# A change to a kernel

A Trainium2 kernel in raw Bass. Each change is traced through the code before it is run; then its result is given, and at the end why.

## The inputs

The reference program's inputs, by name, type and shape:

~~~text
x: float32 [4, 256, 512]
ctx_4096: float32 [4, 1601, 512]
L0_xattn_Wq: float32 [512, 512]
L0_xattn_Wk: float32 [512, 128]
L0_xattn_Wv: float32 [512, 128]
L0_xattn_Wo: float32 [512, 512]
L0_ffn_gate_w: float32 [16, 512]
L0_ffn_u: float32 [896, 512]
L0_ffn_g: float32 [896, 512]
L0_ffn_d: float32 [512, 896]
~~~

## The kernel

This version passes the check below. Parts that the changes do not touch are left out, as marked.

~~~python
from contextlib import ExitStack
import concourse.bass as bass
from concourse import mybir
F32 = mybir.dt.float32
F32R = mybir.dt.float32r
U32 = mybir.dt.uint32
ACT = mybir.ActivationFunctionType
ALU = mybir.AluOpType
AX = mybir.AxisListType
P = 128
B, S, D = 4, 256, 512
SK = 1601
C = D // P
HEADS, KV, HD = 32, 8, 16
REP = HEADS // KV
# ... lines 16 to 24 left out
FOUR = 4
E, INTER = 16, 56
F = E * INTER
FC = F // P
EPS = 1e-5
CONSTS = 9
PARTS = ((0, 0), (0, 1), (1, 0))
ZROW, MROW = 64, 96
SROWS = MROW + 2
KB = 1024
AT_IDENT, AT_EPS, AT_NUMBERS = 0, KB // 2, KB // 2 + 64
AT_ATT = KB
AT_WO = 33 * KB
# ... lines 38 to 43 stand in the diff
AT_GATE = 181 * KB
AT_WO_PARTS = 185 * KB
AT_GATE_RAW = 201 * KB
AT_EXPAND = 204 * KB
# ... lines 48 to 52 left out
def k_base(nc):
    return (nc.sbuf_base + 63) // 64 * 64
def product(pe, out, lhsT, rhs, chunks, first=True, last=True, between=None):
    steps = [(p, q, c) for p, q in PARTS for c in chunks]
    for i, (p, q, c) in enumerate(steps):
        mm = pe.matmul(out, lhsT(p, c), rhs(q, c), start=first and i == 0,
                       stop=last and i == len(steps) - 1)
        if between and (i + 1) % len(chunks) == 0:
# ... lines 61 to 67 stand in the diff
            size *= n
        t = nc.alloc_sbuf_tensor_at(name, shape, dt, offset=base[0])
        base[0] += (size + 63) // 64 * 64
        return t
# ... lines 72 to 81 stand in the diff
    mean_var = sb("mean_var", [P, 8, 2], F32)
# ... lines 83 to 89 stand in the diff
    w_loaded = [sem(f"w_loaded{i}") for i in range(3)]
    w_ready = sem("w_ready")
    w_hi_done = sem("w_hi_done")
    id_zero = sem("id_zero")
    id_ready = sem("id_ready")
    tok_loaded = [sem(f"tok_loaded{i}") for i in range(2)]
# ... lines 96 to 101 left out
    turned = sem("turned")
    turn_hi = sem("turn_hi")
    turn_lo = sem("turn_lo")
    kq_ready = sem("kq_ready")
    kq_hi = sem("kq_hi")
    kq_lo = sem("kq_lo")
# ... lines 108 to 111 left out
    v_free = sem("v_free")
    consts = sem("consts")
# ... lines 114 to 116 left out
    def tiles(r):
        return 4 if r < 3 else 1
    def rows(r):
# ... lines 120 to 125 stand in the diff
        for u in range(2):
            sp.dma_start(tok[u][:], x_tok[512 * u:512 * u + 512, :].rearrange("(t p) d -> p t d", p=P)
                         ).then_inc(tok_loaded[u], 16)
# ... lines 129 to 132 left out
        def load(b, r):
            if isinstance(b, int) and b == 0 and r < 2:
                sp.wait_ge(turned, 4 * (r + 1))
            elif r < 2:
                sp.wait_ge(turned, first_tile(b - 1, r + 2) + tiles(r + 2))
            else:
                sp.wait_ge(turned, first_tile(b, r - 2) + 4)
            src = k.ctx[bass.ds(b, 1), 512 * r:512 * r + P * (tiles(r) - 1) + rows(r), :]
            sp.dma_start(tok[r % 2][0:rows(r), 0:tiles(r), :],
                         src.rearrange("o (t p) d -> p (o t) d", p=rows(r))).then_inc(tok_loaded[r % 2], 16)
        def store_k(b, r):
            sp.wait_ge(kq_lo, QU + 4 * b + r + 1)
            n = P * (tiles(r) - 1) + rows(r)
# ... lines 146 to 148 left out
        def store_q(u):
            for m in range(C):
                sp.wait_ge(kq_lo, 4 * u + m + 1)
# ... lines 152 to 155 left out
        load(0, 0)
        load(0, 1)
        store_q(0)
        load(0, 2)
        store_q(1)
        load(0, 3)
        store_k(0, 0)
        def batch(b):
            for r in range(4):
                load(b, r)
                if r < 3:
                    store_k(b - 1, r + 1)
            store_k(b, 0)
        with sp.Fori(1, B - 1) as b:
# ... lines 170 to 177 stand in the diff
        for r in range(1, 4):
            store_k(B - 1, r)
    def gpsimd(pool):
        nc.gpsimd.memset(k.ident[:], 0.0).then_inc(id_zero, 1)
        pool.wait_ge(id_zero, 1)
        nc.gpsimd.affine_select(out=k.ident[:], in_=k.ident[:], compare_op=ALU.not_equal, fill=1.0, base=0,
                                pattern=[[-1, P]], channel_multiplier=1).then_inc(id_ready, 1)
        for i, (lo, hi) in enumerate(((0, D), (D, D + P), (D + P, D + 2 * P))):
            pool.wait_ge(w_loaded[i], 16)
            nc.gpsimd.tensor_copy(w[0][:, :, lo:hi], wraw[:, :, lo:hi]).then_inc(w_hi_done, 1)
            pool.wait_ge(w_hi_done, i + 1)
# ... lines 189 to 195 stand in the diff
        for i in range(2):
            nc.gpsimd.memset(band[i][:], 0.5).then_inc(consts, 1)
        pool.wait_ge(consts, 4)
        for i in range(2):
            nc.gpsimd.affine_select(out=band[i][:], in_=band[i][:], compare_op=ALU.is_ge, fill=0.0,
                                    base=INTER * E * i, pattern=[[1, F]], channel_multiplier=-INTER
                                    ).then_inc(consts, 1)
            pool.wait_ge(consts, 5 + 2 * i)
            nc.gpsimd.affine_select(out=band[i][:], in_=band[i][:], compare_op=ALU.is_ge, fill=0.0,
                                    base=INTER - 1 - INTER * E * i, pattern=[[-1, F]], channel_multiplier=INTER
                                    ).then_inc(consts, 1)
            pool.wait_ge(consts, 6 + 2 * i)
        nc.gpsimd.tensor_tensor(k.expand[0:2 * E, :], band[0][:], band[1][:], ALU.add).then_inc(consts, 1)
    def tensor(pe):
        early = iter(range(UNITS))
        def row():
# ... lines 212 to 223 stand in the diff
                for c in range(C):
                    mm = pe.transpose(turn_bank[bank_no(r, j)][:, P * c:P * c + np_],
                                      tok[r % 2][0:np_, j, P * c:P * (c + 1)], k.ident[0:np_, 0:np_])
                mm.then_inc(turned, 1)
                if between and j % 2 == 1:
                    between()
        def turn_x(u):
            for j in range(4):
                t = 4 * u + j
                pe.wait_ge(ln_done, t + 1)
                if t >= 3:
                    pe.wait_ge(turn_lo, t - 2)
                for c in range(C):
                    mm = pe.transpose(turn_bank[t % 3][:, P * c:P * (c + 1)], tok[u][:, j, P * c:P * (c + 1)], k.ident[:])
                mm.then_inc(turned, 1)
        def q_of(u):
            pe.wait_ge(turn_lo, 4 * (u + 1))
            pe.wait_ge(w_ready, 1)
            for m in range(C):
                n = 4 * u + m
                if n >= 2:
# ... lines 245 to 256 stand in the diff
            pe.wait_ge(vt_copied, 4 * b + r + 1)
            pe.wait_ge(v_free, 4 * b + r + 1)
            for j in range(n):
                mm = pe.transpose(v_bank[0:np_, P * j:P * (j + 1)], vT[:, P * j:P * j + np_], k.ident[:])
            mm.then_inc(v_ready, 1)
        pe.wait_ge(id_ready, 1)
# ... lines 263 to 279 stand in the diff
        act.sem_inc(v_free, 1)
        def turn_part(slot, j, t, np_, bank):
            act.wait_ge(turned, t + 1)
            src = turn_bank[bank].rearrange("p (c n) -> p c n", c=C)[:, :, 0:np_]
            nc.scalar.activation(tokT[slot][0][:, :, P * j:P * j + np_], src, ACT.Copy).then_inc(turn_hi, 1)
# ... lines 285 to 296 stand in the diff
                n = 4 * u + m
                act.wait_ge(kq_ready, n + 1)
# ... lines 299 to 309 stand in the diff
            act.wait_ge(v_ready, 4 * b + r + 1)
            dst = k.v[0:np_, bass.ds(2 * b, 2), 4 * r:4 * r + n, :].rearrange("p h t d -> p t h d")
            src = v_bank[0:np_, 0:P * n].rearrange("p (t h d) -> p t h d", t=n, h=2)
            nc.scalar.activation(dst, src, ACT.Copy).then_inc(v_free, 1)
        act.wait_ge(eps_ready, 1)
        for u in range(2):
            act.wait_ge(var_ready, 4 * (u + 1))
            nc.scalar.activation(std[:, 4 * u:4 * u + 4], mean_var[:, 4 * u:4 * u + 4, 1], ACT.Sqrt,
                                 bias=k.eps[:]).then_inc(std_ready, 1)
# ... lines 319 to 334 stand in the diff
            dve.wait_ge(turn_hi, t + 1)
            src = turn_bank[bank].rearrange("p (c n) -> p c n", c=C)[:, :, 0:np_]
            hi, lo = (tokT[slot][p][:, :, P * j:P * j + np_] for p in range(2))
            nc.vector.tensor_tensor(lo, src, hi.bitcast(F32), ALU.subtract).then_inc(turn_lo, 1)
        early = iter(range(UNITS))
        def row():
# ... lines 341 to 348 stand in the diff
        def kq_part(n, slot, cols):
            dve.wait_ge(kq_hi, n + 1)
            nc.vector.tensor_tensor(out[slot][1][:, 0:cols], kq_bank[slot][:, 0:cols],
                                    out[slot][0][:, 0:cols].bitcast(F32), ALU.subtract).then_inc(kq_lo, 1)
# ... lines 353 to 359 stand in the diff
            dve.wait_ge(tok_loaded[u], 16)
            for j in range(4):
                nc.vector.bn_stats(stats[:, 4 * u + j, :], tok[u][:, j, :]).then_inc(stats_ready, 1)
# ... lines 363 to 368 left out
            for j in range(4):
                nc.vector.tensor_scalar(tok[u][:, j, :], tok[u][:, j, :], mean_var[:, 4 * u + j, 0:1],
                                        rstd[:, 4 * u + j:4 * u + j + 1], ALU.subtract, ALU.mult
                                        ).then_inc(ln_done, 1)
        for u in range(2):
# ... lines 374 to 391 stand in the diff
    k.all_stored, k.all_v, k.all_kq = 32 * (QU // 2 + 2 * B), 4 * B, QU + 4 * B
    return Programs(sync, gpsimd, tensor, scalar, vector)
def attend(nc, k):
    base = [k_base(nc) + AT_WORK]
    def sb(name, shape, dt):
        size = 4
        for n in shape[1:]:
            size *= n
        t = nc.alloc_sbuf_tensor_at(name, shape, dt, offset=base[0])
        base[0] += (size + 63) // 64 * 64
        return t
    def sem(name):
        return k.sem(name)
    ks, qs = [None] * FOUR, [None] * FOUR
    def operands(i):
        ks[i] = sb(f"ks{i}", [P, SK], F32R)
        qs[i] = sb(f"qs{i}", [P, QC], F32R)
    operands(0)
    piece_max = [sb(f"piece_max{i}", [P, UNITS], F32) for i in range(2)]
# ... lines 411 to 418 stand in the diff
    operands(3)
    vg = [sb(f"vg{i}", [P, TILES, 2 * HD], F32) for i in range(2)]
    probs = [sb(f"probs{i}", [P, QC], F32) for i in range(FOUR)]
    pv = [sb(f"pv{i}", [P, S], F32) for i in range(2)]
    sums = sb("sums", [P, FOUR * QC // P], F32)
    inv_sums = sb("inv_sums", [P, FOUR * QC // P], F32)
    inv = sb("inv", [P, 2, S], F32)
    att = sb("att", [P, 2, S], F32)
    tick = sb("tick", [P, 1], F32)
# ... lines 428 to 434 stand in the diff
    fixed_rows = sem("fixed_rows")
    loaded = [sem(f"qk_loaded{i}") for i in range(FOUR)]
    max_loaded = [sem(f"max_loaded{i}") for i in range(FOUR)]
# ... lines 438 to 441 left out
    scores_ready = sem("scores_ready")
# ... lines 443 to 448 left out
    inv_ready = sem("inv_ready")
    inv_stored = sem("inv_stored")
    inv_loaded = sem("inv_loaded")
# ... lines 452 to 458 stand in the diff
    TURNS = GROUPS // FOUR
# ... lines 460 to 465 stand in the diff
    def units(part):
        return range(UNITS * part // TILES, UNITS * (part + 1) // TILES)
    def row_steps(g, i, t, last):
# ... lines 469 to 477 left out
    def index(g, step, last=False):
        if step == "max":
            return (UNITS + 1) * (g + 1) + (2 if not last else -1)
        if isinstance(g, int) and g == 0:
            return step
# ... lines 483 to 489 stand in the diff
            for u in units(part):
                if u == 3:
                    do(0, 0, "max")
                do(1, 1, u)
    W_UNITS = 3 * FC + 1
    def raw_blocks(n):
        m = n % FC
        if n < 2 * FC:
            return [(k.g_raw, k.u_raw)[n // FC][:, m, P * c:P * (c + 1)] for c in range(C)]
        if n < 3 * FC:
            return [d_raw[:, c, P * m:P * (m + 1)] for c in range(C)]
        return [gate_raw[:, P * c:P * (c + 1)] for c in range(C)]
    def turned_home(n):
        m = n % FC
        if n < 2 * FC:
            return (k.gT_full, k.uT_full)[n // FC][:, :, P * m:P * (m + 1)]
        if n < 3 * FC:
            return k.dT_full[:, m, :].rearrange("p (c n) -> p c n", c=C)
        return k.gateT[0][:, :, 0:E]
    def width(n):
        return P if n < 3 * FC else E
    def turned_bank(n):
        return k.bank[:, n % 4, 0:C * width(n)]
    def turn_slots(last):
        return [divmod(s, TILES) for s in range(1, FOUR * TILES + (0 if last else 1))]
    def stage1_done(engine):
        engine.wait_ge(k.v_done, k.all_v)
        engine.wait_ge(k.v_free, k.all_v + 1)
        engine.wait_ge(k.kq_lo, k.all_kq)
        for i in range(2):
            engine.wait_ge(k.stored[i], k.all_stored)
    def fix_rows(pool, i):
        nc.gpsimd.memset(ks[i][ZROW:MROW, :].bitcast(F32), 0.0).then_inc(fixed_rows, 1)
        nc.gpsimd.memset(ks[i][MROW:SROWS, :].bitcast(F32), 1.0).then_inc(fixed_rows, 1)
        nc.gpsimd.memset(qs[i][ZROW:MROW, :].bitcast(F32), 0.0).then_inc(fixed_rows, 1)
        pool.wait_ge(fixed_rows, 3 * (i + 1))
# ... lines 526 to 532 stand in the diff
        for p in range(2):
            nc.gpsimd.memset(k.gateT[p][:, :, E:].bitcast(F32), 0.0).then_inc(fixed_rows, 1)
        def copy(h, i):
            for rows, t0, t1 in ((P, 0, TILES - 1), (LAST, TILES - 1, TILES)):
                src = k.v[0:rows, bass.ds(h + i // FOUR, 1), t0:t1, HD * (i % FOUR):HD * (i % FOUR + 1)]
                nc.gpsimd.tensor_copy(vg[i % 2][0:rows, t0:t1, 0:HD],
                                      src.rearrange("p o t d -> p (o t) d")).then_inc(v_ready, 1)
        def after():
            nc.gpsimd.tensor_tensor(tick[:], k.eps[:], k.eps[:], ALU.add)
        def divide(h):
# ... lines 543 to 550 left out
            after()
            nc.gpsimd.tensor_tensor(here[1], att[:], here[0].bitcast(F32), ALU.subtract).then_inc(att_lo, 1)
        pool.sem_inc(att_ready, 1)
        pool.sem_inc(att_lo, 1)
# ... lines 555 to 561 stand in the diff
                                ).then_inc(wo_lo, 1)
        def copy_next(h, i):
            pool.wait_ge(pv_done, TILES * (FOUR * h + i + 1))
            copy(h, i + 2)
# ... lines 566 to 576 left out
    def load(sp, h, i):
        g = FOUR * h + i
        for part in range(2):
            sp.dma_start(ks[i][2 * HD * part:2 * HD * (part + 1), :].bitcast(F32),
                         k.k_dram[part, bass.ds(HD * g, HD), :].partition_broadcast(2)
                         ).then_inc(loaded[i], 16)
            src = k.q_dram[part, bass.ds(REP * HD * g, REP * HD), :].rearrange("(h d) q -> d h q", h=REP)
            for row in (HD * part, HD * (part + 2)):
                sp.dma_start(qs[i][row:row + HD, :].bitcast(F32).rearrange("d (h q) -> d h q", h=REP),
                             src).then_inc(loaded[i], 16)
    def sync(sp):
        def put_max(g, i, last=False):
            sp.wait_ge(rows_free, index(g, "max", last) + 1 + 3)
            for n, src in enumerate((max_hi, max_lo)):
                row = MROW + n
                sp.dma_start(qs[i % FOUR][row:row + 1, :].bitcast(F32).rearrange("o (j q) -> o j q", j=NQ),
                             src[i % 2][:].bitcast(F32)).then_inc(max_loaded[i % FOUR], 16)
        def put_pv(h, i):
            sp.wait_ge(pv_free, FOUR * h + i + 2)
            for j in range(REP):
                row = 64 * (i % 2) + HD * j
                sp.dma_start(k.att[1][row:row + HD, bass.ds(2 * h + i // 2, 1), :].bitcast(F32)
# ... lines 599 to 609 left out
        def replicate(h):
            sp.wait_ge(inv_ready, h + 2)
            sp.wait_ge(att_ready, h + 1)
            sp.dma_start(k.inv_dram.rearrange("(a n) (b q) -> (a n b) q", a=2, b=8), inv_sums[:]
                         ).then_inc(inv_stored, 16)
            sp.wait_ge(inv_stored, 16 * (h + 1))
            for c in range(2):
# ... lines 617 to 623 stand in the diff
        load(sp, 0, 3)
        sp.dma_start(k.wo_raw[:], k.wo.rearrange("(c p) n -> p c n", p=P)).then_inc(wo_loaded, 16)
        put_max(0, 0)
        def group(h, i, first):
            put_max(FOUR * h + i + 1, i + 1)
            sp.wait_ge(scores_ready, TILES * (FOUR * h + i + 1))
            load(sp, h + 1, i)
# ... lines 631 to 650 left out
        replicate(TURNS - 1)
        sp.wait_ge(inv_loaded, 32 * TURNS)
    def rows_step_pe(pe, g, i, step, last=False):
# ... lines 654 to 668 stand in the diff
        pe.matmul(bank[:, 0:PIECE], qs[i % FOUR][0:MROW, P * j:P * (j + 1)],
                  ks[i % FOUR][0:MROW, STARTS[piece]:STARTS[piece] + PIECE],
                  start=True, stop=True).then_inc(rows_ready, 1)
    def tensor(pe):
        def rows_step(g, i, step, last=False):
            rows_step_pe(pe, g, i, step, last)
# ... lines 675 to 694 left out
        def slot(h, i, t, last):
            scores(h, i, t)
            for g, ii, step in row_steps(FOUR * h + i, i, t, last):
                rows_step(g, ii, step, last and ii == FOUR - 1)
            p_v(h, *divmod(TILES * i + t - 1, TILES))
        def turn_weights(n):
            for at, loaded_sem, count in ((0, k.gu_loaded, 32), (2 * FC, d_loaded, 16), (3 * FC, gate_loaded, 16)):
# ... lines 702 to 708 stand in the diff
            mm.then_inc(turned, 1)
        weights = iter(range(W_UNITS))
        def row_and_weights(g, i, step):
            n = next(weights, None)
# ... lines 713 to 725 stand in the diff
            rows_step(g, ii, step)
        with pe.Fori(0, TURNS - 1) as h:
            for i, t in turn_slots(False):
                slot(h, i, t, False)
        for i, t in turn_slots(True):
            slot(TURNS - 1, i, t, True)
        p_v(TURNS - 1, FOUR - 1, TILES - 1)
    def scalar(act):
        act.sem_inc(pv_free, 1)
# ... lines 735 to 744 stand in the diff
            nc.scalar.activation(probs[s % FOUR][0:keys(t), :], score_bank[s % 2][0:keys(t), :], ACT.Exp,
                                 scale=HD ** -0.5).then_inc(probs_ready, 1)
        def take_pv(h, i):
# ... lines 748 to 765 left out
    def rows_step_dve(dve, g, i, step, last=False):
        bank, n = bank_of(g, step), index(g, step, last)
        dve.wait_ge(rows_ready, n + 1)
        if step == "max":
            nc.vector.tensor_copy(max_hi[i % 2][:], bank[0:NQ, 0:P]).then_inc(max_split, 1)
            dve.wait_ge(max_split, g + 1)
            nc.vector.tensor_tensor(max_lo[i % 2][:], bank[0:NQ, 0:P], max_hi[i % 2][:].bitcast(F32),
                                    ALU.subtract).then_inc(rows_free, 1)
            return
        nc.vector.tensor_reduce(piece_max[i % 2][:, step:step + 1], bank[:, 0:PIECE], AX.X, ALU.max
                                ).then_inc(rows_free, 1)
        if step == UNITS - 1:
            dve.wait_ge(rows_free, n + 1 + 3)
            nc.vector.tensor_reduce(neg_max[i % 2][:], piece_max[i % 2][:].rearrange("p (j c) -> p j c", c=PIECES),
                                    AX.X, ALU.max, negate=True).then_inc(max_ready, 1)
# ... lines 781 to 793 stand in the diff
            for i, t in turn_slots(False):
                for g, ii, step in row_steps(FOUR * h + i, i, t, False):
                    rows_step(g, ii, step)
                if (i, t) == (0, 8):
                    invert(dve, h)
        for i, t in turn_slots(True):
            for g, ii, step in row_steps(FOUR * (TURNS - 1) + i, i, t, True):
                rows_step(g, ii, step, ii == FOUR - 1)
# ... lines 802 to 805 left out
        for i, (w, parts) in enumerate(((k.gT_full, k.gT), (k.uT_full, k.uT), (k.dT_full, k.dT))):
# ... lines 807 to 810 left out
            nc.vector.tensor_tensor(parts[1][:], w[:], parts[0][:].bitcast(F32), ALU.subtract).then_inc(w_lo, 1)
# ... lines 812 to 814 left out
    k.load, k.fix_rows, k.rows_step_pe, k.rows_step_dve, k.rows_free = load, fix_rows, rows_step_pe, rows_step_dve, rows_free
    k.invert_last = lambda dve: invert(dve, TURNS)
    return Programs(sync, gpsimd, tensor, scalar, vector)
def mix(nc, k):
    def sem(name):
        return k.sem(name)
# ... lines 821 to 823 left out
    def tiny(name, shape, dt=F32, where="small"):
# ... lines 825 to 827 left out
        t = k.at(name, shape, room[where], dt)
# ... lines 829 to 833 left out
    logits, top_logit = tiny("logits", [P, NT, E]), tiny("top_logit", [P, NT, 8])
    exps, total, inv_total = tiny("exps", [P, NT, E]), tiny("total", [P, NT]), tiny("inv_total", [P, NT])
    prob, top, top_at = tiny("prob", [P, NT, E]), tiny("top", [P, NT, 8]), tiny("top_at", [P, NT, 8], U32)
    two, inv_two = tiny("two", [P, NT]), tiny("inv_two", [P, NT])
    share, at_f = tiny("share", [P, NT, 2]), tiny("at_f", [P, NT, 2])
    w1, w2, w = (tiny(f"w_{n}", [P, NT, E], where="more") for n in ("first", "second", "both"))
    wparts = tiny("wparts", [P, NT, 2 * E], where="more")
    assert room["small"] <= AT_TURNED and room["more"] <= AT_EXPAND
    ltT = k.at("ltT", [E, B * S], AT_ATT)
    wo_bank = [k.bank[:, i, :] for i in range(T)]
    turn_bank = [k.bank[:, 2 + i, :] for i in range(2)]
    lt_bank = [k.bank[:, 4 + i, 0:S] for i in range(2)]
    logit_bank = k.bank[:, 3, 0:NT * E]
    wt_bank = k.bank[:, 6:8, :].rearrange("p b n -> p (b n)")
# ... lines 848 to 854 left out
    turned = sem("xn_turned")
    turn_hi, turn_lo = sem("xn_hi"), sem("xn_lo")
# ... lines 857 to 860 left out
    step = sem("router_step")
# ... lines 862 to 867 left out
    def tensor(pe):
        def project_out(t):
# ... lines 870 to 874 left out
            product(pe, wo_bank[t % 2], lambda p, c: k.att[p][:, C * b + c, col:col + P],
                    lambda p, c: k.wo_part[p][:, c, :], range(C)).then_inc(wo_ready, 1)
        def turn(t):
            pe.wait_ge(xn_ready, t + 1)
            if t >= 2:
                pe.wait_ge(turn_lo, t - 1)
            for c in range(C):
                mm = pe.transpose(turn_bank[t % 2][:, P * c:P * (c + 1)], xn[t % 2][:, P * c:P * (c + 1)],
                                  k.ident[:])
            mm.then_inc(turned, 1)
        def logits_of(b):
            pe.wait_ge(turn_lo, T * (b + 1))
# ... lines 887 to 891 left out
            product(pe, lt_bank[b % 2], lambda p, c: k.gateT[p][:, c, :],
                    lambda p, c: k.xnT[p][:, c, S * b:S * (b + 1)], range(C)).then_inc(lt_ready, 1)
# ... lines 894 to 903 left out
        for b in range(B):
            pe.wait_ge(lt_copied, b + 1)
            for t in range(T * b, T * (b + 1)):
                mm = pe.transpose(logit_bank[:, E * t:E * (t + 1)], ltT[:, P * t:P * (t + 1)], k.ident[0:E, 0:E])
# ... lines 908 to 912 left out
        for t in range(NT):
            mm = pe.transpose(wt_bank[0:2 * E, P * t:P * (t + 1)], wparts[:, t, :], k.ident[:])
        mm.then_inc(wt_turned, 1)
    def scalar(act):
# ... lines 917 to 920 left out
        for t in range(NT):
            if t + 1 < NT:
                std_of(t + 1)
            act.wait_ge(turned, t + 1)
            nc.scalar.activation(k.xnT[0][:, :, P * t:P * (t + 1)],
                                 turn_bank[t % 2].rearrange("p (c n) -> p c n", c=C), ACT.Copy
                                 ).then_inc(turn_hi, 1)
            b = t // T - 1
            if b >= 0 and t % T == 0:
                act.wait_ge(lt_ready, b + 1)
                nc.scalar.activation(ltT[:, S * b:S * (b + 1)], lt_bank[b % 2][0:E, :], ACT.Copy
# ... lines 932 to 934 left out
        nc.scalar.activation(ltT[:, S * b:S * (b + 1)], lt_bank[b % 2][0:E, :], ACT.Copy).then_inc(lt_copied, 1)
# ... lines 936 to 941 left out
        nc.scalar.activation(k.wT[0:2 * E, :], wt_bank[0:2 * E, :], ACT.Copy).then_inc(wt_ready, 1)
    def vector(dve):
        dve.wait_ge(k.x_loaded, 16)
        dve.wait_ge(k.consts, CONSTS)
# ... lines 946 to 955 left out
        def normalise(t):
# ... lines 957 to 959 left out
            if t >= 2:
                dve.wait_ge(turned, t - 1)
            V.tensor_scalar(xn[t % 2][:], k.res[:, t, :], mean_var[:, t, 0:1], rstd[:, t:t + 1], ALU.subtract,
                            ALU.mult).then_inc(xn_ready, 1)
        def split(t):
# ... lines 965 to 968 left out
            hi, lo = (k.xnT[p][:, :, P * t:P * (t + 1)] for p in range(2))
            V.tensor_tensor(lo, turn_bank[t % 2].rearrange("p (c n) -> p c n", c=C), hi.bitcast(F32),
                            ALU.subtract).then_inc(turn_lo, 1)
# ... lines 972 to 987 left out
        def over(column):
            return column.broadcast_to([P, NT, E])
# ... lines 990 to 993 left out
        V.tensor_tensor(logits[:], logits[:], over(top_logit[:, :, 0:1]), ALU.subtract).then_inc(less_top, 1)
# ... lines 995 to 1012 left out
        numbers = k.expert_no[:].unsqueeze(1).broadcast_to([P, NT, E])
# ... lines 1014 to 1021 left out
        mark(V.tensor_copy(wparts[:, :, 0:E].bitcast(F32R), w[:]))
        marked()
        V.tensor_tensor(wparts[:, :, E:], w[:], wparts[:, :, 0:E], ALU.subtract).then_inc(w_split, 1)
    k.wt_ready = wt_ready
    return Programs(None, gpsimd, tensor, scalar, vector)
def experts(nc, k):
    def sem(name):
        return k.sem(name)
    T = S // P
    h = [k.at(f"h_{n}", [P, FC, S], AT_ATT + 7 * KB * i, F32R) for i, n in enumerate(("hi", "lo"))]
    work = AT_ATT + 14 * KB
    BANK = (0, 1, 0, 1, 0, 1, 2)
    tanh = [k.at(f"tanh{i}", [P, S], work + KB * i) for i in range(3)]
    gated = k.at("gated", [P, S], work + 3 * KB)
    gated_up = k.at("gated_up", [P, S], work + 4 * KB)
    full = [k.at(f"h_full{i}", [P, S], work + KB * (5 + i)) for i in range(3)]
    gu_bank = [k.bank[:, i, :] for i in range(3)]
    share_bank = [k.bank[:, 3 + i, 0:S] for i in range(3)]
    down_bank = [k.bank[:, 6 + t, :] for t in range(T)]
# ... lines 1041 to 1051 left out
    def turn_slots():
        return [divmod(s, FC) for s in range(2, FC + 2)]
# ... lines 1054 to 1060 left out
    def gate_up(pe, b, m):
        for i, w in enumerate((k.gT, k.uT)):
            product(pe, gu_bank[BANK[m]][:, S * i:S * (i + 1)], lambda p, c: w[p][:, c, P * m:P * (m + 1)],
                    lambda p, c: k.xnT[p][:, c, bass.ds(S * b, S)], range(C))
    def tensor(pe):
        def first(b, m):
            n = FC * b + m
            if not isinstance(n, int) or n >= 2:
# ... lines 1069 to 1072 left out
        def second(b, m):
            pe.wait_ge(h_ready, FC * b + m + 1)
            if m == 0:
                pe.wait_ge(down_free, b + 1)
            for t in range(T):
                mm = product(pe, down_bank[t], lambda p, c: h[p][:, c, P * t:P * (t + 1)],
                             lambda p, c: k.dT[p][:, c, :], [m], first=m == 0, last=m == FC - 1)
            if m == FC - 1:
                mm.then_inc(down_ready, 1)
        pe.wait_ge(k.wt_ready, 1)
        pe.wait_ge(k.consts, CONSTS)
        first(0, 0)
        first(0, 1)
        with pe.Fori(0, B - 1) as b:
            for i, m in turn_slots():
                first(b + i, m)
                second(b, FC * i + m - 2)
        for i, m in turn_slots():
            if i == 0:
                first(B - 1, m)
            second(B - 1, FC * i + m - 2)
    def scalar(act):
        def gate(b, m):
            act.wait_ge(gu_ready, FC * b + m + 1)
            nc.scalar.activation(tanh[BANK[m]][:], gu_bank[BANK[m]][:, 0:S], ACT.Tanh, scale=0.5
                                 ).then_inc(tanh_ready, 1)
        def hi_part(b, m):
            act.wait_ge(full_ready, FC * b + m + 1)
# ... lines 1101 to 1104 left out
        with act.Fori(0, B - 1) as b:
            for i, m in turn_slots():
                gate(b + i, m)
                hi_part(b + (FC * i + m - 1) // FC, (m - 1) % FC)
        for m in range(2, FC):
            gate(B - 1, m)
            hi_part(B - 1, m - 1)
        hi_part(B - 1, FC - 1)
    def vector(dve):
        dve.sem_inc(down_free, 1)
        V = nc.vector
        def gate(b, m):
            n, i = FC * b + m, BANK[m]
# ... lines 1118 to 1124 left out
        def lo_part(b, m):
            dve.wait_ge(h_hi, FC * b + m + 1)
            V.tensor_tensor(h[1][:, m, :], full[BANK[m]][:], h[0][:, m, :].bitcast(F32), ALU.subtract
# ... lines 1128 to 1138 left out
        with dve.Fori(0, B - 1) as b:
            for i, m in turn_slots():
                gate(b + i, m)
                lo_part(b + (FC * i + m - 1) // FC, (m - 1) % FC)
            output(b)
        for m in range(2, FC):
            gate(B - 1, m)
            lo_part(B - 1, m - 1)
        lo_part(B - 1, FC - 1)
# ... lines 1148 to 1150 left out
def build(nc, x, ctx_4096, wq, wk, wv, wo, gate_w, u, g, d, y):
    with ExitStack() as ctx:
        k = Plan()
        k.x, k.ctx, k.wq, k.wk, k.wv, k.wo, k.gate_w, k.u, k.g, k.d, k.y = x, ctx_4096, wq, wk, wv, wo, gate_w, u, g, d, y
        psum = ctx.enter_context(nc.psum_tensor("psum", [P, 8, 512], F32))
        k.bank = psum
        fixed = k_base(nc)
        def at(name, shape, offset, dt=F32):
            return nc.alloc_sbuf_tensor_at(name, shape, dt, offset=fixed + offset)
        k.at = at
        k.ident = at("ident", [P, P], AT_IDENT)
        k.eps = at("eps", [P, 1], AT_EPS)
        k.expert_no = at("expert_no", [P, E], AT_NUMBERS)
        k.g_raw, k.u_raw = (at(f"{n}_raw", [P, FC, D], AT_ATT + 14 * KB * i) for i, n in enumerate(("g", "u")))
        k.att = [at(f"att_{n}", [P, B * C, S], AT_ATT + 16 * KB * i, F32R) for i, n in enumerate(("hi", "lo"))]
        k.wo_raw = at("wo_raw", [P, C, D], AT_WO)
        k.wo_part = [at(f"wo_{n}", [P, C, D], AT_WO_PARTS + 8 * KB * i, F32R) for i, n in enumerate(("hi", "lo"))]
        shapes = [P, C, F], [P, C, F], [P, FC, D]
        k.gT_full, k.uT_full, k.dT_full = (at(f"{n}T_full", shape, AT_TURNED + 14 * KB * i)
                                           for i, (n, shape) in enumerate(zip("gud", shapes)))
        k.gT, k.uT, k.dT = ([at(f"{n}T_{p}", shape, start + 14 * KB * i, F32R)
                             for p, start in (("hi", AT_V), ("lo", AT_TURNED))]
                            for i, (n, shape) in enumerate(zip("gud", shapes)))
        k.gateT = [at(f"gateT_{n}", [P, C, P], AT_GATE + 2 * KB * i, F32R) for i, n in enumerate(("hi", "lo"))]
        k.expand = at("expand", [P, F], AT_EXPAND, F32R)
        k.res = at("res", [P, B * S // P, D], AT_RES)
        k.xnT = [at(f"xnT_{n}", [P, C, B * S], AT_XN + 16 * KB * i, F32R) for i, n in enumerate(("hi", "lo"))]
        k.wT = at("wT", [P, B * S], AT_WT, F32R)
        k.v = at("v", [P, 2 * B, TILES, REP * HD], AT_V)
        k.k_dram = nc.dram_tensor("k_parts", [2, GROUPS * HD, SK], F32, kind="Internal").ap()
        k.q_dram = nc.dram_tensor("q_parts", [2, B * D, S], F32, kind="Internal").ap()
        k.sums_dram, k.inv_dram = (nc.dram_tensor(n, [FOUR * REP, S], F32, kind="Internal").ap()
                                   for n in ("sums", "inv_sums_dram"))
        k.sem = lambda name: ctx.enter_context(nc.semaphore(name))
# ... lines 1185 to 1189 left out
        def _(sp):
# ... lines 1191 to 1194 left out
        def _(pool):
# ... lines 1196 to 1199 left out
        def _(pe):
# ... lines 1201 to 1203 left out
        def _(act):
# ... lines 1205 to 1207 left out
        def _(dve):
# ... lines 1209 to 1213 left out
def kernel(**inputs):
# ... lines 1215 to 1224 left out
    for i, (shape, dtype) in enumerate(_OUTS):
# ... lines 1226 to 1231 left out
~~~

## The check

Each version is built for the chip and then run in the instruction-level simulator with its race detector on. The run must end, and the outputs must be finite and agree with the reference within bounds. A version can fail by a data race, a semaphore race, a deadlock, NaN or inf, wrong values, a read of memory that it has not written, or a refusal by the build. The simulator fills memory that was never written with NaN and refuses most reads of bytes that still belong to an earlier tile.

## Change 1, to the kernel above

~~~diff
--- before.py
+++ after.py
@@ -38,6 +38,7 @@
 AT_TURNED = 41 * KB
 AT_V = 83 * KB
 AT_WORK = 109 * KB
+AT_EARLY_END = AT_WORK + 23 * KB
 AT_RES = AT_WORK + 17 * KB
 AT_XN = AT_RES + 16 * KB
 AT_WT = AT_XN + 32 * KB
@@ -61,7 +62,7 @@
             between()
     return mm
 def project(nc, k):
-    base = [k_base(nc) + AT_WORK]
+    base = [k_base(nc) + AT_EARLY_END]
     def sb(name, shape, dt):
         size = 4
         for n in shape[1:]:
@@ -72,10 +73,10 @@
     def sem(name):
         return k.sem(name)
     wraw = sb("wraw", [P, C, D + 2 * P], F32)
-    base[0] += KB
     w = [sb(f"w{n}", [P, C, D + 2 * P], F32R) for n in ("hi", "lo")]
     tok = [sb(f"tok{i}", [P, 4, D], F32) for i in range(2)]
-    tokT = [[sb(f"tokT{n}{i}", [P, C, 4 * P], F32R) for n in ("hi", "lo")] for i in range(2)]
+    tokT = [[k.at(f"tokT{n}{i}", [P, C, 4 * P], AT_TURNED + 8 * KB * (2 * i + j), F32R)
+             for j, n in enumerate(("hi", "lo"))] for i in range(2)]
     out = [[sb(f"out{n}{i}", [P, 4 * P], F32R) for n in ("hi", "lo")] for i in range(2)]
     vT = k.at("vT", [P, 4 * P], AT_WO - 2 * KB)
     stats = sb("stats", [P, 8, 6], F32)
@@ -83,7 +84,7 @@
     std = sb("std", [P, 8], F32)
     rstd = sb("rstd", [P, 8], F32)
     assert base[0] - k_base(nc) <= AT_EXPAND
-    band = [k.at(f"band{i}", [2 * E, F], AT_TURNED + 4 * KB * i) for i in range(2)]
+    band = [k.at(f"band{i}", [2 * E, F], AT_TURNED + 32 * KB + 4 * KB * i) for i in range(2)]
     turn_bank = [k.bank[:, i, :] for i in range(3)]
     kq_bank = [k.bank[:, 4 + i, :] for i in range(2)]
     vt_bank, v_bank = k.bank[:, 6, :], k.bank[:, 7, :]
@@ -120,6 +121,9 @@
         return P if r < 3 else LAST
     def bank_no(r, j):
         return (4 * r + j) % 3
+    FIRST_TILES, LAST_TILE = range(3), range(3, 4)
+    def following(b, r):
+        return b + (r + 1) // 4, (r + 1) % 4
     def first_tile(b, r):
         return X_TILES + TILES * b + 4 * r
     def sync(sp):
@@ -170,8 +174,8 @@
             batch(b)
         for i in range(2):
             sp.wait_ge(stored[i], 32 * (QU // 2 + 2))
-        sp.wait_ge(w_ready, 3)
-        k.load(sp, 0, 0)
+        for i in range(2):
+            k.load(sp, 0, i)
         batch(B - 1)
         for raw, w_dram in ((k.g_raw, k.g), (k.u_raw, k.u)):
             sp.dma_start(raw[:], w_dram.rearrange("(m p) d -> p m d", p=P)).then_inc(k.gu_loaded, 16)
@@ -189,7 +193,8 @@
             nc.gpsimd.tensor_tensor(w[1][:, :, lo:hi], wraw[:, :, lo:hi], w[0][:, :, lo:hi].bitcast(F32),
                                     ALU.subtract).then_inc(w_ready, 1)
         pool.wait_ge(w_ready, 3)
-        k.fix_rows(pool, 0)
+        for i in range(2):
+            k.fix_rows(pool, i)
         nc.gpsimd.memset(k.expand[:].bitcast(F32), 0.0).then_inc(consts, 1)
         nc.gpsimd.iota(k.expert_no[:], [[1, E]], base=0, channel_multiplier=0,
                        allow_small_or_imprecise_dtypes=True).then_inc(consts, 1)
@@ -212,12 +217,13 @@
             step = next(early, None)
             if step is not None:
                 k.rows_step_pe(pe, 0, 0, step)
-        def turn_ctx(b, r, between=None):
-            pe.wait_ge(tok_loaded[r % 2], 16 * (2 + 2 * b + r // 2))
-            if r == 0:
-                pe.wait_ge(turn_lo, first_tile(b, 0))
+        def turn_ctx(b, r, some, between=None):
+            if some[0] == 0:
+                pe.wait_ge(tok_loaded[r % 2], 16 * (2 + 2 * b + r // 2))
+                if r == 0:
+                    pe.wait_ge(turn_lo, first_tile(b, 0))
             np_ = rows(r)
-            for j in range(tiles(r)):
+            for j in some[:tiles(r)]:
                 t = first_tile(b, r) + j
                 if j > 0 or r > 0:
                     pe.wait_ge(turn_lo, t - 2)
@@ -245,12 +251,16 @@
                     pe.wait_ge(kq_lo, n - 1)
                 product(pe, kq_bank[n % 2], lambda p, c: w[p][:, c, P * m:P * (m + 1)],
                         lambda p, c: tokT[u][p][:, c, :], range(C)).then_inc(kq_ready, 1)
-        def kv_of(b, r, between=None):
+        def unit(b, r, then, between=None):
+            if then:
+                turn_ctx(*then, FIRST_TILES, between)
             n, np_ = tiles(r), rows(r)
             pe.wait_ge(turn_lo, first_tile(b, r) + n)
             cols = P * (n - 1) + np_ + np_ % 2
             product(pe, vt_bank[:, 0:cols], lambda p, c: w[p][:, c, D + P:D + 2 * P],
                     lambda p, c: tokT[r % 2][p][:, c, 0:cols], range(C), between=between).then_inc(vt_ready, 1)
+            if then and then[1] < 3:
+                turn_ctx(*then, LAST_TILE, between)
             pe.wait_ge(kq_lo, QU + 4 * b + r - 1)
             product(pe, kq_bank[r % 2][:, 0:cols], lambda p, c: w[p][:, c, D:D + P],
                     lambda p, c: tokT[r % 2][p][:, c, 0:cols], range(C), between=between).then_inc(kq_ready, 1)
@@ -263,17 +273,14 @@
         turn_x(0)
         turn_x(1)
         q_of(0)
-        turn_ctx(0, 0)
+        turn_ctx(0, 0, range(4))
         q_of(1)
         pe.wait_ge(w_ready, 3)
         with pe.Fori(0, B - 1) as b:
             for r in range(4):
-                turn_ctx(b + (r + 1) // 4, (r + 1) % 4)
-                kv_of(b, r)
+                unit(b, r, following(b, r))
         for r in range(4):
-            if r < 3:
-                turn_ctx(B - 1, r + 1, row)
-            kv_of(B - 1, r, row)
+            unit(B - 1, r, following(B - 1, r) if r < 3 else None, row)
         for _ in range(UNITS):
             row()
     def scalar(act):
@@ -285,12 +292,12 @@
         def turn_x(u):
             for j in range(4):
                 turn_part(u, j, 4 * u + j, P, (4 * u + j) % 3)
-        def turn_ctx(b, r):
+        def turn_ctx(b, r, some):
             if isinstance(b, int) and b == 0 and r == 0:
                 act.wait_ge(kq_ready, 4)
-            else:
+            elif some[0] == 0:
                 act.wait_ge(kq_ready, QU + 4 * b + r - 1)
-            for j in range(tiles(r)):
+            for j in some[:tiles(r)]:
                 turn_part(r % 2, j, first_tile(b, r) + j, rows(r), bank_no(r, j))
         def q_of(u):
             for m in range(C):
@@ -299,11 +306,15 @@
                 if n >= 2:
                     act.wait_ge(stored[n % 2], 32 * (n // 2))
                 nc.scalar.activation(out[n % 2][0][:], kq_bank[n % 2], ACT.Copy).then_inc(kq_hi, 1)
-        def kv_of(b, r):
+        def unit(b, r, then):
+            if then:
+                turn_ctx(*then, FIRST_TILES)
             n, np_ = tiles(r), rows(r)
             cols = P * (n - 1) + np_
             act.wait_ge(vt_ready, 4 * b + r + 1)
             nc.scalar.activation(vT[:, 0:cols], vt_bank[:, 0:cols], ACT.Copy).then_inc(vt_copied, 1)
+            if then and then[1] < 3:
+                turn_ctx(*then, LAST_TILE)
             act.wait_ge(kq_ready, QU + 4 * b + r + 1)
             act.wait_ge(stored[r % 2], 32 * (QU // 2 + 2 * b + r // 2))
             nc.scalar.activation(out[r % 2][0][:, 0:cols], kq_bank[r % 2][:, 0:cols], ACT.Copy).then_inc(kq_hi, 1)
@@ -319,16 +330,13 @@
         turn_x(0)
         turn_x(1)
         q_of(0)
-        turn_ctx(0, 0)
+        turn_ctx(0, 0, range(4))
         q_of(1)
         with act.Fori(0, B - 1) as b:
             for r in range(4):
-                turn_ctx(b + (r + 1) // 4, (r + 1) % 4)
-                kv_of(b, r)
+                unit(b, r, following(b, r))
         for r in range(4):
-            if r < 3:
-                turn_ctx(B - 1, r + 1)
-            kv_of(B - 1, r)
+            unit(B - 1, r, following(B - 1, r) if r < 3 else None)
     def vector(dve):
         dve.sem_inc(k.rows_free, 3)
         def turn_part(slot, j, t, np_, bank):
@@ -341,8 +349,8 @@
             step = next(early, None)
             if step is not None:
                 k.rows_step_dve(dve, 0, 0, step)
-        def turn_ctx(b, r, between=None):
-            for j in range(tiles(r)):
+        def turn_ctx(b, r, some, between=None):
+            for j in some[:tiles(r)]:
                 turn_part(r % 2, j, first_tile(b, r) + j, rows(r), bank_no(r, j))
                 if between and j % 2 == 1:
                     between()
@@ -353,7 +361,13 @@
         def q_of(u):
             for m in range(C):
                 kq_part(4 * u + m, m % 2, 4 * P)
-        def kv_of(b, r):
+        def unit(b, r, then, between=None):
+            for some in (FIRST_TILES, LAST_TILE):
+                if then and (some[0] == 0 or then[1] < 3):
+                    turn_ctx(*then, some, between)
+                if between:
+                    for _ in PARTS:
+                        between()
             kq_part(QU + 4 * b + r, r % 2, P * (tiles(r) - 1) + rows(r))
         nc.vector.memset(k.eps[:], EPS).then_inc(eps_ready, 1)
         for u in range(2):
@@ -374,18 +388,13 @@
             for j in range(4):
                 turn_part(u, j, 4 * u + j, P, (4 * u + j) % 3)
         q_of(0)
-        turn_ctx(0, 0)
+        turn_ctx(0, 0, range(4))
         q_of(1)
         with dve.Fori(0, B - 1) as b:
             for r in range(4):
-                turn_ctx(b + (r + 1) // 4, (r + 1) % 4)
-                kv_of(b, r)
+                unit(b, r, following(b, r))
         for r in range(4):
-            if r < 3:
-                turn_ctx(B - 1, r + 1, row)
-            for _ in range(2 * len(PARTS)):
-                row()
-            kv_of(B - 1, r)
+            unit(B - 1, r, following(B - 1, r) if r < 3 else None, row)
         for _ in range(UNITS):
             row()
     k.consts, k.stored, k.v_free, k.kq_lo, k.v_done = consts, stored, v_free, kq_lo, v_ready
@@ -411,8 +420,8 @@
     neg_max = [sb(f"neg_max{i}", [P, NQ], F32) for i in range(2)]
     max_hi = [sb(f"max_hi{i}", [NQ, P], F32R) for i in range(2)]
     max_lo = [sb(f"max_lo{i}", [NQ, P], F32R) for i in range(2)]
-    assert base[0] - k_base(nc) <= AT_WORK + 13 * KB
     operands(1)
+    assert base[0] - k_base(nc) <= AT_EARLY_END
     assert base[0] - k_base(nc) >= AT_RES
     operands(2)
     assert base[0] - k_base(nc) >= AT_XN
@@ -428,7 +437,7 @@
     assert base[0] - k_base(nc) <= AT_GATE
     d_raw = k.at("d_raw", [P, C, F], AT_WO_PARTS)
     gate_raw = k.at("gate_raw", [E, D], AT_GATE_RAW)
-    early_bank = k.bank[:, 3, :]
+    early_bank = [k.bank[:, i, :] for i in (3, 0, 1, 2)]
     score_bank = [k.bank[:, 2 * i:2 * i + 2, :].rearrange("p b n -> p (b n)") for i in range(2)]
     pv_bank = k.bank[:, 4, 0:S]
     row_bank = [k.bank[:, 5 + i, :] for i in range(3)]
@@ -452,7 +461,7 @@
     att_ready, att_hi, att_lo = sem("att_ready"), sem("att_hi"), sem("att_lo")
     d_loaded, gate_loaded, wo_loaded = sem("d_loaded"), sem("gate_loaded"), sem("wo_loaded")
     turned = sem("w_turned")
-    copied = sem("w_copied")
+    copied = [sem(f"w_copied{i}") for i in range(2)]
     gate_lo = sem("gate_lo")
     wo_hi, wo_lo = sem("wo_hi"), sem("wo_lo")
     w_hi, w_lo = sem("w_hi"), sem("w_lo")
@@ -460,6 +469,7 @@
     MOVES = 16 * (REP + 1)
     FIXED = 3 * FOUR + 4
     AHEAD = TILES + 6
+    ONE_BANK = 22
     PER_TURN = FOUR * (UNITS + 1)
     def keys(t):
         return P if t < TILES - 1 else LAST
@@ -483,7 +493,7 @@
         return (UNITS + 1) * g - 1 + step + (step >= 3)
     def bank_of(g, step):
         if isinstance(g, int) and g == 0 and step != "max":
-            return early_bank
+            return early_bank[0 if step < ONE_BANK else 1 + (step - ONE_BANK) % 3]
         return row_bank[index(0 if step == "max" or (isinstance(g, int) and g == 0) else 3, step) % 3]
     def first_rows(do):
         for part in range(AHEAD - TILES):
@@ -526,7 +536,7 @@
     def gpsimd(pool):
         stage1_done(pool)
         pool.wait_ge(k.consts, CONSTS)
-        for i in range(1, FOUR):
+        for i in range(2, FOUR):
             fix_rows(pool, i)
         for i in range(2):
             nc.gpsimd.memset(vg[i][:, :, HD:], 1.0).then_inc(fixed_rows, 1)
@@ -555,7 +565,8 @@
         copy(0, 0)
         copy(0, 1)
         pool.wait_ge(wo_loaded, 16)
-        pool.wait_ge(copied, 3 * FC)
+        for i in range(2):
+            pool.wait_ge(copied[i], (3 * FC + 1 - i) // 2)
         nc.gpsimd.tensor_copy(k.wo_part[0][:], k.wo_raw[:]).then_inc(wo_hi, 1)
         pool.wait_ge(wo_hi, 1)
         nc.gpsimd.tensor_tensor(k.wo_part[1][:], k.wo_raw[:], k.wo_part[0][:].bitcast(F32), ALU.subtract
@@ -617,7 +628,6 @@
                 src = k.inv_dram[8 * c:8 * (c + 1), :].unsqueeze(1).broadcast_to([8, HD, S])
                 sp.dma_start(inv[:, c, :], src).then_inc(inv_loaded, 16)
         stage1_done(sp)
-        load(sp, 0, 1)
         sp.dma_start(d_raw[:], k.d.rearrange("(c p) f -> p c f", p=P)).then_inc(d_loaded, 16)
         sp.dma_start(gate_raw[:], k.gate_w).then_inc(gate_loaded, 16)
         load(sp, 0, 2)
@@ -654,15 +664,15 @@
         bank = bank_of(g, step)
         if step == "max":
             pe.wait_ge(max_ready, g + 1)
-        if bank is early_bank:
+        if isinstance(g, int) and g == 0 and step != "max" and step < ONE_BANK:
             pe.wait_ge(rows_free, step + 3)
         else:
             pe.wait_ge(rows_free, index(g, step, last) + 1)
         if step == "max":
             pe.transpose(bank[0:NQ, 0:P], neg_max[i % 2][:], k.ident[:]).then_inc(rows_ready, 1)
             return
-        if bank is early_bank and step == 0:
-            pe.wait_ge(fixed_rows, 3)
+        if isinstance(g, int) and g < 2 and step == 0:
+            pe.wait_ge(fixed_rows, 3 * (g + 1))
         if step == 0:
             pe.wait_ge(loaded[i % FOUR], 24 * (g - i % FOUR) + 96)
         j, piece = divmod(step, PIECES)
@@ -702,7 +712,7 @@
                 if n == at:
                     pe.wait_ge(loaded_sem, count)
             if n >= 4:
-                pe.wait_ge(copied, n - 3)
+                pe.wait_ge(copied[n % 2], n // 2 - 1)
             w = width(n)
             for c, blk in enumerate(raw_blocks(n)):
                 mm = pe.transpose(turned_bank(n)[:, w * c:w * (c + 1)], blk, k.ident[0:w, 0:w])
@@ -713,13 +723,15 @@
             if n is not None:
                 turn_weights(n)
             rows_step(g, i, step)
-        stage1_done(pe)
+        pe.wait_ge(k.kq_lo, k.all_kq)
+        pe.wait_ge(k.v_free, k.all_v + 1)
         pe.wait_ge(rows_free, UNITS + 3)
-        pe.wait_ge(fixed_rows, FIXED)
         first_rows(row_and_weights)
         for n in weights:
             turn_weights(n)
-        pe.wait_ge(copied, W_UNITS)
+        pe.wait_ge(fixed_rows, FIXED)
+        for i in range(2):
+            pe.wait_ge(copied[i], (W_UNITS + 1 - i) // 2)
         pe.wait_ge(gate_lo, 1)
         scores(0, 0, 0)
         for g, ii, step in row_steps(0, 0, 0, False):
@@ -735,10 +747,10 @@
         for i in range(2):
             act.sem_inc(pv_moved[i], MOVES)
         act.wait_ge(k.consts, CONSTS)
-        for n in range(W_UNITS):
+        for n in range(0, W_UNITS, 2):
             act.wait_ge(turned, n + 1)
             nc.scalar.activation(turned_home(n), turned_bank(n).rearrange("p (c n) -> p c n", c=C), ACT.Copy
-                                 ).then_inc(copied, 1)
+                                 ).then_inc(copied[0], 1)
         def exponential(h, i, t):
             s = TILES * i + t
             act.wait_ge(scores_ready, TILES * FOUR * h + s + 1)
@@ -781,13 +793,29 @@
     def vector(dve):
         def rows_step(g, i, step, last=False):
             rows_step_dve(dve, g, i, step, last)
-        first_rows(rows_step)
+        weights = iter(range(W_UNITS))
+        def copy_weights(n):
+            src = turned_bank(n).rearrange("p (c n) -> p c n", c=C)
+            if n % 2:
+                dve.wait_ge(turned, n + 1)
+                nc.vector.tensor_copy(turned_home(n), src).then_inc(copied[1], 1)
+        def row_and_weights(g, i, step):
+            n = next(weights, None)
+            if n is not None:
+                copy_weights(n)
+            rows_step(g, i, step)
+        dve.wait_ge(k.v_done, k.all_v)
+        dve.wait_ge(k.consts, CONSTS)
+        first_rows(row_and_weights)
+        for n in weights:
+            copy_weights(n)
+        n = W_UNITS - 1
+        assert n % 2
+        dve.wait_ge(copied[1], W_UNITS // 2)
+        nc.vector.tensor_tensor(k.gateT[1][:, :, 0:E], turned_bank(n).rearrange("p (c n) -> p c n", c=C),
+                                k.gateT[0][:, :, 0:E].bitcast(F32), ALU.subtract).then_inc(gate_lo, 1)
         stage1_done(dve)
         nc.vector.memset(sums[:], 1.0).then_inc(sums_loaded, 16)
-        n = W_UNITS - 1
-        dve.wait_ge(copied, W_UNITS)
-        nc.vector.tensor_tensor(k.gateT[1][:, :, 0:E], turned_bank(n).rearrange("p (c n) -> p c n", c=C),
-                                k.gateT[0][:, :, 0:E].bitcast(F32), ALU.subtract).then_inc(gate_lo, 1)
         for g, ii, step in row_steps(0, 0, 0, False):
             rows_step(g, ii, step)
         with dve.Fori(0, TURNS - 1) as h:
~~~

### Trace

1. Hunks in order.
 - `AT_EARLY_END` = 132 KB. `project` now allocates from there. `tokT` moves to `AT_TURNED` + 0..32 KB, `band` to `AT_TURNED` + 32 KB.
 - `FIRST_TILES`, `LAST_TILE`, `following`: range and tuple helpers.
 - sync: `load(0, 1)` moves into stage 1 and `w_ready` is no longer waited there.
 - gpsimd: `fix_rows(1)` moves into stage 1.
 - tensor, scalar, vector: `kv_of` becomes `unit`, with the next context's fourth tile turned between the vt and kq products.
 - attend: new assert. `early_bank` becomes banks 3, 0, 1, 2 with `ONE_BANK = 22`. `copied` becomes two semaphores. Odd weight units go to DVE. PE drops the `stored` waits and delays `FIXED`. DVE delays `stage1_done`.

2. Does the space fit? `project` in KB: wraw 132-144, w 144-168, tok 168-184, out 184-192, then small tiles of 192+64+64+64 bytes. That is below 204. In `attend`, ks0 is 6404 bytes, padded to 6464, and qs0 is 4096, so 10560 together. QC is REP*S = 1024, so NQ = 8. Four pieces are needed for 1601 keys in 512-wide banks, so UNITS = 32, which also fits `(step - ONE_BANK)` and the 33-step index. piece_max takes 256, neg_max 128, max_hi 1024 and max_lo 1024. The sum is 12992, and `operands(1)` makes it 23552 = 23*1024. `<= AT_EARLY_END` holds with zero bytes spare. After `operands(2)` the base is 135168+10560 = 145728, against AT_XN = 145408: it holds.

3. tokT 41-73 KB, band 73-76.5 and 77-80.5 KB, v 83-109 KB, vT 31-33 KB, g_raw/u_raw 1-29 KB: disjoint. Can the weight copies into `gT_full` (41 KB on) hit a live tokT? They wait on `turned`, and PE turns only after `kq_lo` reaches all_kq, so the last products that read tokT are complete. Can `dT_full` (69-83 KB) hit band? ACT and now DVE wait `consts` at CONSTS = 9. The increments are 1+1+2+4+1 = 9, the last being the add that reads band. Closed.

4. Early `load(0, 1)` writes ks1/qs1 inside 121.7-132 KB, where stage 1 now has nothing, so the dropped `w_ready` wait protected only wraw's old place. Its sources are the batch-0 keys and q. `stored[i]` at 32*(4+2) = 192 covers four q units and two batch-0 units per slot. The load writes partitions 0-63; `fix_rows(1)` writes 64-97. PE waits `loaded[1]` at 24*0+96 = 96, which is six DMAs of 16, and `fixed_rows` at 6. The pool waits 3 before issuing the second set and 6 before anything later, so no other increments can meet those values. Later sets give 12, then 2+2, which is 16 = FIXED.

5. `unit` on the three engines. For r = 0 then = (b, 1): the first turn call takes j = 0, 1, 2 and the second j = 3. For r = 2 then = (b, 3): `range(3)[:1]` is tile 0 only and `then[1] < 3` skips the second. For r = 3 then = (b+1, 0): both calls. No tile is lost, and the tile order is unchanged on all three.

6. Could splitting the turn deadlock? PE turns tile j = 3 after `turn_lo` t-2, so tile j = 0 has been split. ACT has handled j = 0..2 before it waits `vt_ready`; PE's vt product waits only for the previous context's tiles. ACT then copies vt, handles tile 3 and waits for kq. DVE takes tiles 0-2, tile 3, then `kq_part`. SP's load(b, 2) waits for the last tile of (b, 0), turned in unit (b-1, 3) ahead of kq. The only store that unit needs is (b-1, 1), issued after load(b, 0), whose tile wait is met in unit (b-1, 1). No cycle.

7. Is tokT's slot free when ACT writes (b, r+1)? The wait is `kq_ready` QU+4b+r, so kq of (b, r-1) is done, and its vt product is earlier. The second call has no wait but follows the first on ACT. Closed.

8. Early rows. PE per unit: r = 0 gives 1+3+1+3 = 8, r = 1 gives 8, r = 2 gives 0+3+0+3 = 6, total 22. DVE gives the same: 1, three, 1, three, and so on. So steps 0..21 use bank 3, and step 22, the first in bank 0, falls inside unit r = 3. Do banks 0-2 still hold turned tiles? That unit began with `pe.wait_ge(turn_lo, first_tile(b, r) + n)`, which is every tile of the last batch split, and DVE's split follows ACT's read. Banks 0-2 are free. This is exactly the ONE_BANK boundary.

9. Reuse: step 22 waits `rows_free` 23. Step 25 returns to bank 0 with 26, that is 23 consumed after the initial 3, so step 22 is read. Steps below 22 keep step+3. The remaining rows are 6 in r = 3 and 4 after, totalling 32 on both engines. PE then waits 35 before `turned_bank` uses banks 0-3.

10. PE no longer waits `stored`. It writes only PSUM: banks 4 and 5 are covered by `kq_lo`, 6 by `vt_copied`, 7 by `v_free` 17.

11. Split `copied`. Unit n waits `copied[n % 2]` at n//2 - 1: n = 4 needs 1 (unit 0), n = 5 needs 1 (unit 1), n = 21 needs 9 (units 1..17). Right. The full waits are 11 and 11 for 22 units; the pool's are 11 and 10 for 21. DVE's own before the gate subtraction is 11, so unit 21 is included. PE and DVE both place weight n before row n, and 14 units plus one max give 15 interleaved pairs, then seven weights. DVE's odd copies never wait on a later row. VectorE may read PSUM, and the float32r output form matches max_hi's `tensor_copy`.

12. DVE writes gateT before `stage1_done(dve)`. gateT_hi is 181-183 KB (old tok1), gateT_lo 183-185 KB, and its chunks 2 and 3 begin at 184 and 184.5 KB, inside out_hi0, which the last k store reads by DMA. Is that store complete? The write follows `turned` 22, and PE's unit 14 waited `d_loaded`. The SP issues that DMA after `stage1_done(sp)`, which waits both `stored` at all_stored. The Trainium skill's DMA page says the full increment means the data has landed. The chain store, SP, d_raw, PE, `turned`, DVE orders it.

13. sums, in the old tok/w range, is still set after `stage1_done(dve)`. piece_max[1] and max_hi lie below 132 KB, so earlier DVE rows touch nothing of stage 1. `fixed_rows` FIXED still stands before `scores(0, 0, 0)`, and the pool raises it without waiting for `copied`. Users of `copied` in left-out lines, if any, cannot be judged.

14. No fault was found in the printed lines. The riskiest new access is the gateT_lo write over out_hi0, closed by `d_loaded` through `stage1_done(sp)`; next come rows in banks 0-2, closed by the `turn_lo` wait in unit r = 3. The assert with zero spare bytes holds. The forecast is a pass.

Verdict before the run: it passes the check (chance of passing: 88 in 100).

### Result

The version passed the check.

## Why change 1 passed

A near version failed with a data race:

~~~text
PsumBankConflict: PSUM bank conflict (core 0): PE WRITE(psum) and the earlier DVE READ(psum) both use PSUM bank 1, partitions 0-31, and nothing orders them: the earlier instruction is DVE instruction #172 and engine PE is only synchronized with DVE instructions through #171.
Prior Instruction I-5408 : DVE TensorTensor wait:S[w_copied1]>=11 out=[dt.float32r@gateT_lo_69_set:[[512, 128], [128, 4], [1, 16]]] in=[dt.float32@psum_set+512:[[4096, 128], [1, 64]], dt.float32@gateT_hi_68_set:[[512, 128], [128, 4], [1, 16]]] op=AluOpType.subtract  update:S[gate_lo]++1
[cut]
~~~

From that version to this one:

~~~diff
--- before.py
+++ after.py
@@ -733,4 +733,5 @@
         for i in range(2):
             pe.wait_ge(copied[i], (W_UNITS + 1 - i) // 2)
+        pe.wait_ge(gate_lo, 1)
         scores(0, 0, 0)
         for g, ii, step in row_steps(0, 0, 0, False):
~~~

The place that breaks most easily is PSUM bank 1 at the end of the weight turning. The last unit is n = 21, and `k.bank[:, n % 4, ...]` puts it in bank 1. DVE reads that bank twice: once in `copy_weights(21)`, which raises `copied[1]` to 11, and again in the subtraction into `k.gateT[1]`, which raises `gate_lo`. The waits on `copied` at 11 and 11 cover only the first read.

Next on PE comes `scores(0, 0, 0)`. By `2 * i:2 * i + 2`, score bank 0 spans banks 0 and 1. The line `pe.wait_ge(gate_lo, 1)`, kept in the edited block, makes PE wait for the second read.

The near version lacks only that line. Its message names I-5408, a subtraction with `wait:S[w_copied1]>=11` and `update:S[gate_lo]++1`, as DVE #172, with PE synchronized only through #171. #171 is likely the copy of unit 21. The writing PE instruction is not named; it is likely the second score matmul, the one that writes bank 1, whose body is left out.

The rule comes from the message and from the Trainium skill's PSUM page: accesses by two engines to one bank and quadrant need an order.

On a chip. No chip run of this version is shown, and a pass in the simulator leaves that open.

The trace in hindsight. The forecast was right, but step 14 ranks another access as riskiest, and no step names the second read of bank 1 or closes it with `gate_lo`. Step 11 came nearest: its counts of 11 and 11 recount correctly, and it puts the gate subtraction after them, yet it stops before the scores.

Step 12 is false in "out_hi0, which the last k store reads by DMA". By `out[r % 2]`, out_hi0 serves r = 2; the last store, `store_k(B - 1, 3)`, uses slot 1. Its conclusion stands, since `stage1_done(sp)` waits both `stored` semaphores.

The spaces (23552, 145728) and rows (8 + 8 + 6 = 22) recount correctly. The pass settles the doubts about the zero-spare assert and deadlock. Step 13 left unseen users of `copied` open.

To carry over. When a completion semaphore is split and a second read of the same PSUM bank moves on its engine, check that what the next writer of the bank waits for covers that last read, not only the copy.
